# A change to a kernel

A Trainium2 kernel in Tile. Each change is traced through the code before it is run; then its result is given, and at the end why.

## The inputs

From the reference program:

~~~python
kernel_name = 'mk_decoder_preln_d4_seqx_r8_5da453'
~~~

The reference program's inputs, by name, type and shape:

~~~text
x: float32 [32, 128, 128]
ctx_1024: float32 [32, 128, 128]
mask_BxS2_ik0: int32 [32, 128]
mask_BxSxS2_fk0: float32 [32, 128, 128]
L0_attn_in_proj_w: float32 [800, 128]
L0_attn_conv_w: float32 [512, 4]
L0_attn_conv_b: float32 [512]
L0_attn_dt_bias: float32 [32]
L0_attn_A_log: float32 [32]
L0_attn_D_skip: float32 [32]
L0_attn_norm_w: float32 [256]
L0_attn_out_proj_w: float32 [128, 256]
L0_attn_ln_w: float32 [128]
L0_attn_ln_b: float32 [128]
L0_xattn_Wq1: float32 [128, 512]
L0_xattn_Wk1: float32 [128, 512]
L0_xattn_Wv1: float32 [128, 512]
L0_xattn_Wk2: float32 [128, 512]
L0_xattn_Wv2: float32 [128, 512]
L0_xattn_Wo: float32 [512, 128]
L0_xattn_bo: float32 [128]
L0_ffn_gate_w: float32 [16, 128]
L0_ffn_gate_bias: float32 [16]
L0_ffn_Wg: float32 [16, 64, 128]
L0_ffn_Wu: float32 [16, 64, 128]
L0_ffn_Wd: float32 [16, 128, 64]
L0_ffn_Ws_g: float32 [128, 128]
L0_ffn_Ws_u: float32 [128, 128]
L0_ffn_Ws_d: float32 [128, 128]
L1_attn_Wc_down: float32 [128, 64]
L1_attn_Wq_up: float32 [64, 128]
L1_attn_Wkv_up: float32 [64, 16]
L1_attn_Wc_proj: float32 [128, 128]
L1_xattn_Wq: float32 [128, 128]
L1_xattn_bq: float32 [128]
L1_xattn_Wk: float32 [128, 128]
L1_xattn_bk: float32 [128]
L1_xattn_Wv: float32 [128, 128]
L1_xattn_bv: float32 [128]
L1_xattn_Wo: float32 [128, 128]
L1_xattn_bo: float32 [128]
L1_ffn_rw1: float32 [128, 128]
L1_ffn_rb1: float32 [128]
L1_ffn_rw2: float32 [128, 8]
L1_ffn_rb2: float32 [8]
L1_ffn_ew1: float32 [8, 128, 256]
L1_ffn_eb1: float32 [8, 256]
L1_ffn_ew2: float32 [8, 256, 128]
L1_ffn_eb2: float32 [8, 128]
L2_attn_wq: float32 [128, 128]
L2_attn_bq: float32 [128]
L2_attn_wk: float32 [128, 128]
L2_attn_bk: float32 [128]
L2_attn_wv: float32 [128, 128]
L2_attn_bv: float32 [128]
L2_xattn_wq: float32 [128, 128]
L2_xattn_wk: float32 [128, 128]
L2_xattn_wv: float32 [128, 128]
L2_xattn_fc_w: float32 [128, 128]
L2_xattn_fc_b: float32 [128]
L2_xattn_rel_table: float32 [511, 16]
L2_ffn_Wr: float32 [128, 8]
L2_ffn_Wu: float32 [7, 128, 512]
L2_ffn_Wg: float32 [7, 128, 512]
L2_ffn_Wd: float32 [7, 512, 128]
L2_ffn_Wu_s: float32 [128, 512]
L2_ffn_Wg_s: float32 [128, 512]
L2_ffn_Wd_s: float32 [512, 128]
L3_attn_key_param: float32 [1, 32, 128]
L3_attn_Wq: float32 [128, 128]
L3_attn_bq: float32 [128]
L3_attn_Wk: float32 [128, 128]
L3_attn_bk: float32 [128]
L3_attn_Wv: float32 [128, 128]
L3_attn_bv: float32 [128]
L3_attn_Wo: float32 [128, 128]
L3_attn_bo: float32 [128]
L3_xattn_Wout: float32 [128, 128]
L3_xattn_bout: float32 [128]
L3_ffn_weight_q: int8 [128, 128]
L3_ffn_weight_scale: float32 [128]
L3_ffn_bias: float32 [128]
~~~

## The kernel

This version passes the check below. Parts that the changes do not touch are left out, as marked.

~~~python
from contextlib import ExitStack
import numpy as np
import concourse.bacc as bacc
import concourse.bass as bass
import concourse.tile as tile
from concourse import mybir
from concourse.bass_utils import run_bass_kernel_spmd
F32 = mybir.dt.float32
BF16 = mybir.dt.bfloat16
I32 = mybir.dt.int32
I8 = mybir.dt.int8
AF = mybir.ActivationFunctionType
ALU = mybir.AluOpType
AX = mybir.AxisListType
PSUM = bass.MemoryType.PSUM
B, S, D = 32, 128, 128
VALS = 6
CBLS = 4
HALF = B * S // 2
G = 8
J = 4
UNIT = 1536
EPS = 1e-5
# ... lines 24 to 26 left out
        self.at, self.parts, self.n = {}, [], 0
# ... lines 28 to 30 left out
        self.at[name] = (a.shape[0], self.n, a.shape[1])
# ... lines 32 to 41 left out
def constants():
# ... lines 43 to 62 left out
    c.add("nhalf", np.full((128, 4), -0.5))
# ... lines 64 to 72 left out
def layout(i):
    first, small, rows, wide = Columns(), Columns(), Columns(), Columns()
# ... lines 75 to 80 left out
    first.add("norm_w", split(i["L0_attn_norm_w"][:, None]))
# ... lines 82 to 127 left out
    units = []
    def unit(*parts):
        n = sum(a.shape[1] for a in parts)
        units.append(np.concatenate([*parts, np.zeros((128, UNIT - n), np.float32)], 1))
    unit(i["L0_xattn_Wq1"], i["L0_xattn_Wk1"], i["L0_xattn_Wk2"])
    unit(i["L0_xattn_Wv1"], i["L0_xattn_Wv2"], split(i["L0_xattn_Wo"]))
    unit(i["L0_ffn_Wg"].transpose(2, 0, 1).reshape(128, 1024))
    unit(i["L0_ffn_Wu"].transpose(2, 0, 1).reshape(128, 1024))
    unit(split(i["L0_ffn_Wd"].transpose(0, 2, 1).reshape(1024, 128)))
    up = i["L1_ffn_ew1"].transpose(1, 0, 2).reshape(128, 2048)
    down = split(i["L1_ffn_ew2"].reshape(2048, 128))
    unit(up[:, :1024])
    unit(up[:, 1024:], down[:, :512])
    unit(down[:, 512:])
    shared = (i["L2_ffn_Wu_s"], i["L2_ffn_Wg_s"], split(i["L2_ffn_Wd_s"]))
    unit(*shared)
    experts = [(i["L2_ffn_Wu"][e], i["L2_ffn_Wg"][e], split(i["L2_ffn_Wd"][e])) for e in range(7)] + [shared]
    experts = np.concatenate([np.concatenate(parts, 1) for parts in experts], 0)
    return first, small, wide, rows, np.concatenate(units, 1), experts
class Ordered:
# ... lines 148 to 151 left out
    def __getattr__(self, name):
        f = getattr(self.engine, name)
        def call(*args, **kwargs):
            d = self.made = f(*args, **kwargs)
            if self.kept:
                if self.last is not None:
# ... lines 158 to 163 left out
def program(ctx, tc, cols, x, ctxt, mask, drop, dfirst, dsmall, dwide, drows, dunits, dexperts, dconst, drel, dwq, out):
    nc = tc.nc
    V, A, T = (Ordered(tc, engine) for engine in (nc.vector, nc.scalar, nc.tensor))
    P, SY = Ordered(tc, nc.gpsimd), nc.sync
    cfirst, csmall, cwide, crows, cconst = cols
    const = ctx.enter_context(tc.tile_pool(name="const", bufs=1))
    units = ctx.enter_context(tc.tile_pool(name="units", bufs=4))
# ... lines 171 to 173 left out
    dram = ctx.enter_context(tc.tile_pool(name="dram", bufs=1, space=bass.MemoryType.DRAM))
    pp = ctx.enter_context(tc.tile_pool(name="pp", bufs=2, space=PSUM))
    def ps(shape=(128, 512), dtype=F32):
        return pp.tile(list(shape), dtype, tag="ps", name="ps", bufs=2)
# ... lines 178 to 189 left out
    def small(*shape):
        n = int(np.prod(shape))
        return sm.tile([128, *shape], F32, tag=f"s{n}", name="s", bufs=4 if n < 128 else 2)
# ... lines 193 to 195 left out
    def mm(o, lhsT, rhs, start=True, stop=True):
        T.matmul(o, lhsT=lhsT, rhs=rhs, start=start, stop=stop)
# ... lines 198 to 201 left out
    def bc(ap, axis, n):
        ap = ap.unsqueeze(axis)
        shape = list(ap.shape)
        shape[axis] = n
        return ap.to_broadcast(shape)
    turn = [0]
    def evac(o, p):
        turn[0] ^= 1
        if turn[0]:
            A.copy(o, p)
        else:
            V.tensor_copy(o, p)
    cs = const.tile([128, cconst.n], F32, name="cs")
    K = {n: cconst.view(cs, n) for n in cconst.at}
    ident = K["ident"]
    xg = []
    for i in range(G):
        t = const.tile([128, J, D], F32, name=f"x{i}")
        SY.dma_start(out=t, in_=x[i * J : i * J + J].rearrange("b s d -> s b d"))
        xg.append(t)
        if i == 0:
# ... lines 223 to 228 stand in the diff
            A.dma_start(out=wr, in_=drows)
    ws = const.tile([128, csmall.n], F32, name="ws")
    A.dma_start(out=ws, in_=dsmall)
    W0 = {n: cfirst.view(w0, n) for n in cfirst.at}
    WW = {n: cwide.view(ww, n, 128) for n in cwide.at}
    WR = {n: crows.view(wr, n) for n in crows.at}
    W = {n: csmall.view(ws, n) for n in csmall.at}
    U = {}
    def load_units(*which):
        for u in which:
            t = units.tile([128, UNIT], F32, tag="unit", name=f"u{u}")
            SY.dma_start(out=t, in_=dunits[:, u * UNIT : (u + 1) * UNIT])
            U[u] = t
    ones1 = K["ones"][0:1, :]
    ones4 = K["ones4"]
# ... lines 244 to 248 left out
    V.tensor_copy(acausal, W0["acausal"])
    flip = const.tile([128, 128], BF16, name="flip")
    V.tensor_copy(flip, W0["flip"])
# ... lines 252 to 264 left out
    def norm(src, o, by=None, by2=None):
        st, mv, rs = small(J, 6), small(J, 2), small(J)
        for j in range(J):
            V.bn_stats(st[:, j, :], src[:, j, :])
        for j in range(J):
            V.bn_aggr(mv[:, j, :], st[:, j, :])
        if by is not None:
            P.tensor_tensor(rs, mv[:, :, 1], by2, ALU.mult)
            P.tensor_scalar(rs, rs, EPS, None, ALU.add)
        else:
            P.tensor_scalar(rs, mv[:, :, 1], EPS, None, ALU.add)
        P.tensor_tensor(rs, rs, K["nhalf"], ALU.pow)
        if by is not None:
            P.tensor_tensor(rs, rs, by, ALU.mult)
        for j in range(J):
            V.tensor_scalar(o[:, j, :], src[:, j, :], mv[:, j, 0:1], rs[:, j : j + 1], ALU.subtract, ALU.mult)
    def norm_act(src, o):
        st, mv, rs, sh = small(J, 6), small(J, 2), small(J), small(J)
        for j in range(J):
            V.bn_stats(st[:, j, :], src[:, j, :])
        for j in range(J):
            V.bn_aggr(mv[:, j, :], st[:, j, :])
        V.tensor_scalar(rs, mv[:, :, 1], EPS, None, ALU.add)
        P.tensor_tensor(rs, rs, K["nhalf"], ALU.pow)
        yield
        V.scalar_tensor_tensor(sh, mv[:, :, 0], -1.0, rs, ALU.mult, ALU.mult)
        for j in range(J):
            A.activation(o[:, j, :], src[:, j, :], AF.Identity, bias=sh[:, j : j + 1], scale=rs[:, j : j + 1])
        yield
    def layernorm_act(i):
        xn = mid.tile([128, J, D], F32, tag="xn", name="xn", bufs=2)
        steps = norm_act(xg[i], xn)
# ... lines 297 to 300 left out
        transposed(xn, xnT, A.copy)
        yield xnT
    def layernorm(i, xn=None, xnT=None):
        if xn is None:
            xn = mid.tile([128, J, D], F32, tag="xn", name="xn", bufs=2)
            xnT = mid.tile([128, 512], F32, tag="xnT", name="xnT", bufs=2)
        norm(xg[i], xn)
        transposed(xn, xnT, A.copy)
        return xn, xnT
    def normed(i):
        xn = mid.tile([128, J, D], F32, tag="xn", name="xn", bufs=2)
        st, mv, rs = small(J, 6), small(J, 2), small(J)
        for j in range(J):
            V.bn_stats(st[:, j, :], xg[i][:, j, :])
        for j in range(J):
            V.bn_aggr(mv[:, j, :], st[:, j, :])
        P.tensor_scalar(rs, mv[:, :, 1], EPS, None, ALU.add)
        P.tensor_tensor(rs, rs, K["nhalf"], ALU.pow)
        for j in range(J):
            P.tensor_scalar(xn[:, j, :], xg[i][:, j, :], mv[:, j, 0:1], rs[:, j : j + 1], ALU.subtract, ALU.mult)
        return xn
    def turned_over(xn):
        xnT = mid.tile([128, 512], F32, tag="xnT", name="xnT", bufs=2)
        return transposed(xn, xnT, A.copy)
    def add_x(i, p):
        V.tensor_tensor(xg[i], xg[i], p, ALU.add)
# ... lines 327 to 333 left out
    def first_k_steps(v, e, k, sel, n):
        tile_of = bmid if n * e * e <= 512 else bbig
        gt, eq = tile_of((128, n, e, e)), tile_of((128, n, e, e))
        other, own = bc(v, 2, e), bc(v, 3, e)
# ... lines 338 to 341 left out
        tri = bc(K[f"tri{e}"], 1, n).rearrange("p a (i j) -> p a i j", i=e)
# ... lines 343 to 347 left out
        V.tensor_reduce(rank, gt, AX.X, ALU.add)
        V.tensor_scalar(sel, rank, k - 0.5, None, ALU.is_lt)
        yield
    def first_k(v, e, k, sel=None, n=J):
        sel = small(n, e) if sel is None else sel
        for _ in first_k_steps(v, e, k, sel, n):
# ... lines 354 to 360 left out
    def part_tiles():
        tiles = [sm.tile([128, J, 128], BF16, tag="cbl", name="wparts", bufs=CBLS) for _ in range(2)]
# ... lines 363 to 380 left out
    def expand_keys(w, src, bias=None):
        o = gbig((128, 4, 512))
        p, k = ps(), bmid()
        mm(p, w, src)
        if bias is None:
            A.copy(k, p)
        else:
            A.activation(k, p, AF.Identity, bias=bias)
        for n in range(4):
            P.tensor_scalar(o[:, n, :], k, K["n4"][:, n : n + 1], None, ALU.mult)
# ... lines 391 to 399 left out
    def attention16(*layers):
        held, probs, turned, outs, ahead = {}, {}, {}, {}, {}
        groups = len(layers) * G
        def scores(n):
            g, j = n // J, n % J
            _, scale, extra, _, _, rel, own = layers[g // G]
# ... lines 406 to 409 left out
            halves = [two((128, 2, 4, 128)) for _ in range(2)]
# ... lines 411 to 418 left out
            for half in range(2):
                src = halves[half].rearrange("p r n k -> p (r n) k")
                eight = slice(8 * half, 8 * half + 8)
                if rel is not None:
                    V.tensor_tensor(pr[:, eight, :], src, rel[:, eight, :], ALU.add)
                    src = pr[:, eight, :]
                sources[half] = src
                V.tensor_reduce(nm[:, eight], src, AX.X, ALU.max)
                joint = [r for r in range(2) if not own[2 * half + r]]
                if joint:
                    at = slice(4 * joint[0], 4 * joint[-1] + 4)
                    heads = slice(8 * half + at.start, 8 * half + at.stop)
                    V.tensor_tensor(pr[:, heads, :], src[:, at, :], bc(nm[:, heads], 2, 128), ALU.subtract)
                for r in range(2):
                    if own[2 * half + r]:
                        heads = slice(8 * half + 4 * r, 8 * half + 4 * r + 4)
                        V.tensor_scalar(nm[:, heads], nm[:, heads], -scale, None, ALU.mult)
            def exponentials(half):
                joint = [r for r in range(2) if not own[2 * half + r]]
                if joint:
                    heads = slice(8 * half + 4 * joint[0], 8 * half + 4 * joint[-1] + 4)
                    A.activation(pr[:, heads, :], pr[:, heads, :], AF.Exp, scale=scale)
                for r in range(2):
                    if own[2 * half + r]:
                        for k in range(4 * r, 4 * r + 4):
                            h = 8 * half + k
                            A.activation(pr[:, h], sources[half][:, k], AF.Exp, bias=nm[:, h : h + 1], scale=scale)
            return exponentials
        def transposes(n, half):
            if half == 0:
                turned[n] = bbig((128, 16, 128))
            for r in (2 * half, 2 * half + 1):
# ... lines 451 to 453 left out
                A.copy(turned[n][:, 4 * r : 4 * r + 4, :], t)
# ... lines 455 to 478 left out
        def lead():
            for _ in range(5):
# ... lines 481 to 520 left out
    def project(i, yT, wo, bo):
# ... lines 522 to 524 left out
        if bo is not None:
            P.tensor_tensor(xg[i], xg[i], bc(bo, 1, J), ALU.add)
        add_x(i, p)
    def linearT(w, src, bias=None, scale=1.0):
        p = ps()
        mm(p, w, src)
        o = gmid()
        if bias is not None:
            A.activation(o, p, AF.Identity, bias=bias, scale=scale)
        else:
            A.mul(o, p, scale)
        return o
    def head_values(src, w, bv):
        p, f = ps((128, J, 128)), bmid((128, J, 128))
        for j in range(J):
            mm(p[:, j], src[:, j * 128 : (j + 1) * 128], w)
        A.copy(f, p)
        tiles = []
        for j in range(J):
            v, fj = values_tile(), f[:, j].rearrange("p (r n e) -> p r n e", r=4, n=4)
            if bv is None:
                P.tensor_copy(diagonal(v), fj)
            else:
                P.tensor_tensor(diagonal(v), fj, bv.rearrange("p (r n e) -> p r n e", r=4, n=4), ALU.add)
            tiles.append(v)
        return lambda j, r, n: flat(tiles[j][:, r, n])
    def layer0(lead):
        na = const.tile([128, 32], F32, name="na")
# ... lines 553 to 560 stand in the diff
        for t in (*kept[0:2], more):
            P.memset(t, 0.0)
        sides = []
        for n in range(2):
            t = kept[0][:, n].rearrange("p (j s r c) -> p j s r c", j=J, s=2, r=4)
            for token, side, at in ((0, 0, 0), (64, 0, 8), (0, 1, 16)):
                one = bc(bc(ident[:, token : token + 1], 1, J), 2, 4)
                P.tensor_copy(t[:, :, side, :, at : at + 8], one.to_broadcast([128, J, 4, 8]))
            sides.append(t)
        xds = [t.rearrange("p (a n m e) -> p a n m e", a=8, n=4, m=4) for t in (kept[1][:, 0], kept[1][:, 1], more[:, 0:1024])]
        rights = [kept[2][:, n, 0:512].rearrange("p (a k) -> p a k", a=8) for n in range(2)]
        xts = [kept[2][:, n, 512:768] for n in range(2)]
        xes = [t[0:64] for t in (kept[2][:, 0, 768:1024], kept[2][:, 1, 768:1024], more[:, 1024:1280])]
        norms, zs, convs, dts, fronts, mids, sums, offs, outs, late = {}, {}, {}, {}, {}, {}, {}, {}, {}, {}
        def conv(g, c):
            p, x = ps((128, J, 128)), bmid((128, J, 128))
            mm(flat(p), W0["xbc"][:, c * 128 : (c + 1) * 128], norms[g])
            A.copy(x, p)
            yield
            o = gmid((128, J, 128))
            w = W0["cw"][:, 4 * c : 4 * c + 4]
            A.activation(o, x, AF.Identity, bias=W0["cb"][:, c : c + 1], scale=w[:, 3:4])
# ... lines 583 to 587 left out
            A.activation(x, o, AF.Tanh, scale=0.5)
            yield
            V.scalar_tensor_tensor(o, x, 1.0, o, ALU.add, ALU.mult)
            convs[g, c] = o
            yield
        def gate(g, b):
            p, z, t = ps((128, J, 128)), mid.tile([128, J, 128], F32, tag="val", name="z", bufs=VALS), bmid((128, J, 128))
            mm(flat(p), W0["zd"][:, b * 128 : b * 128 + 128], norms[g])
            A.copy(z, p)
            A.activation(t, z, AF.Tanh, scale=0.5)
            yield
# ... lines 599 to 629 stand in the diff
            xnT, side = norms[g], sides[g % 2]
            both, dA = (sm.tile([128, *shape], F32, tag=n, name=n, bufs=k) for n, shape, k in (("dts", (2, J, 32), 2), ("dA", (J, 32), 1)))
            dt, dte = both[:, 0], both[:, 1]
            p = ps((128, J, 32))
            for j in range(J):
                mm(p[:, j], xnT[:, j * 128 : (j + 1) * 128], W0["zd"][:, 256:288])
            V.tensor_tensor(dt, p, bc(WW["m_dt_bias"], 1, J), ALU.add)
            yield
            A.activation(dt, dt, AF.Tanh, scale=0.5)
            yield
            V.tensor_scalar(dt, dt, 0.0495, 0.0505, ALU.mult, ALU.add)
            V.tensor_tensor(dA, dt, bc(na, 1, J), ALU.mult)
# ... lines 642 to 648 left out
            mm(p.rearrange("p j h -> p (j h)"), W0["past64"], dA[0:64].rearrange("p j h -> p (j h)"))
# ... lines 650 to 654 left out
        def first(n):
# ... lines 656 to 661 left out
            mm(p[:, 256:320], edge, W0["fold64"])
            mm(p[:, 128:256], left, W0["upper64"])
# ... lines 664 to 668 left out
            A.copy(cbl[:, 0:320], p)
            A.activation(cbl[:, 320:384], p[:, 256:320], AF.Exp)
            P.tensor_tensor(right, bc(cbl[:, 256:320], 1, 8), bc(W0["hm24"], 2, 64), ALU.mult)
# ... lines 672 to 674 left out
            A.copy(xt, p)
            P.tensor_tensor(diagonal(xd), xt.rearrange("p (a n e) -> p a n e", a=8, n=4),
                            bc(dt[:, j, :].rearrange("p (a n) -> p a n", a=8), 3, 8), ALU.mult)
            P.tensor_tensor(xe.rearrange("p (h e) -> p h e", e=8), xt[0:64].rearrange("p (h e) -> p h e", e=8),
                            bc(dte[0:64, j, :], 2, 8), ALU.mult)
            fronts[n] = xd, xe, cbl, right
        def second(n):
            _, _, cbl, right = fronts[n]
            segs = [two((128, 2, 8, 64)) for _ in range(2)]
            for r in range(4):
                mm(segs[r // 2][:, r % 2], identb, bc(acausal, 1, 8), True, False)
# ... lines 686 to 693 left out
        def weighted(n, h):
            m = mids[n][0]
            V.tensor_tensor(m[:, h], m[:, h], bc(fronts[n][2][:, 0:64], 1, 16), ALU.mult)
        def third(n):
            i, j = n // J, n % J
            (xd, xe, cbl, _), m = fronts.pop(n), mids.pop(n)[0].rearrange("p s h q -> p (s h) q")
            if j == 0:
                sums[i] = [acc((128, 2, J, 64)) for _ in range(2)]
# ... lines 702 to 712 left out
            for b in range(2):
                mm(p[:, 1, b], K["spread"][:, 128 * b : 128 * b + 128], cbl[:, 320:384])
            A.copy(cbl[:, 128:384], p.rearrange("p s b q -> p (s b q)"))
            both = cbl[:, 128:384].rearrange("p (s b q) -> p s b q", s=2, b=2)
            V.tensor_tensor(offs[i][:, :, j], both[:, 0], both[:, 1], ALU.mult)
        def joined(g):
            ys, sq = [], []
            tile_of = gmid if g == G - 1 else bmid
            for b in range(2):
                y = tile_of((128, J, 128))
                for ch in (1, 0):
                    at = slice(64 * ch, 64 * ch + 64)
                    V.scalar_tensor_tensor(y[:, :, at], convs[g, b][:, :, at], W0["D"][:, b : b + 1], sums[g][ch][:, b], ALU.mult, ALU.add)
                ys.append(y)
            for b, y in enumerate(ys):
                V.tensor_tensor(y[:, :, 64:128], y[:, :, 64:128], offs[g][:, b], ALU.add)
                V.tensor_tensor(y, y, zs.pop((g, b)), ALU.mult)
            yield
            for y in ys:
                q = tile_of((128, J, 128))
# ... lines 733 to 758 stand in the diff
                key = what, g, *more
                if key not in late:
                    late[key] = what(g, *more)
                next(late[key], None)
        follow(T, A, V)
        go(entry, 0)
        go(entry, 0)
        go(entry, 0)
        go(entry, 1)
        go(entry, 0)
# ... lines 769 to 796 left out
        for n in range(-2, G * J):
# ... lines 798 to 806 left out
            if j == 0:
                go(decays, i + 1)
                go(joined, i - 1)
                go(gate, i, 0)
            elif j == 1:
                go(joined, i - 1)
            elif j == 2:
                go(entry, i + 3)
                go(decays, i + 2)
                go(decays, i + 2)
            elif j == 3:
                go(gate, i + 1, 1)
# ... lines 819 to 830 stand in the diff
            if 0 <= n + 1 < G * J:
                weighted(n + 1, 0)
            if 0 <= n < G * J:
                third(n)
            if 0 <= n + 1 < G * J:
                weighted(n + 1, 1)
            go_conv()
            if j == 0:
                go(joined, i - 1)
                go(entry, i + 2)
            elif j == 1:
                go(joined, i - 1)
# ... lines 843 to 851 left out
        go(joined, G - 1)
        next(lead)
        go(joined, G - 1)
        next(lead)
        go(joined, G - 1)
        follow()
        return late[joined, G - 1]
    def layer1():
        ua, ub = U[0], U[1]
        ctxs, normal, sources, keys, queries, values, probs, outs, heads = ({} for _ in range(9))
        def prepare(i, step):
# ... lines 863 to 865 left out
            else:
                transposed(ctxs.pop(i), ctxT[i], A.copy)
                sources[i] = turned_over(normal.pop(i))
                P.tensor_tensor(xg[i], xg[i], bc(WW["x0_bo"], 1, J), ALU.add)
        def project_in(n):
# ... lines 871 to 875 left out
            for w, src, o, copy in ((0, sources[i], q, A.copy), (1, sources[i], k[:, :, 0:128], V.tensor_copy),
                                    (2, ctxT[i], k[:, :, 128:256], A.copy)):
                p = ps((128, 4, 128))
                for c in range(4):
                    mm(p[:, c], ua[:, w * 512 + c * 128 : w * 512 + c * 128 + 128], src[:, at])
                copy(o, p)
            queries[n] = q
        def project_values(n):
            i, j = n // J, n % J
            values[n] = [mid.tile([128, 512], F32, tag="val", name="v", bufs=VALS) for _ in range(2)]
            for k, src in ((0, sources[i]), (1, ctxT[i])):
                p = ps()
                mm(p, src[:, j * 128 : j * 128 + 128], ub[:, k * 512 : (k + 1) * 512])
                V.tensor_copy(values[n][k], p)
        def scores(n, c2):
# ... lines 891 to 900 left out
            V.tensor_reduce(m, s.rearrange("p h c k -> p (h c) k"), AX.X, ALU.max)
            V.tensor_scalar(m, m, -0.125, None, ALU.mult)
            def exponentials():
                for half in range(2):
                    for k in range(2):
                        h = 4 * c2 + 2 * k + half
                        A.activation(pr[:, h, :], s[:, half, k, :], AF.Exp, bias=m[:, 2 * half + k : 2 * half + k + 1], scale=0.125,
                                     accum_out=den[:, h : h + 1])
            def scaled():
                four = slice(4 * c2, 4 * c2 + 4)
                V.reciprocal(nm[:, four], den[:, four])
                (V if c2 else P).tensor_tensor(pr[:, four, :], pr[:, four, :], bc(nm[:, four], 2, 256), ALU.mult)
            return exponentials, scaled
        def transposes(n, half):
# ... lines 915 to 917 left out
            for r in (2 * half, 2 * half + 1):
# ... lines 919 to 921 left out
                (V.tensor_copy if r else A.copy)(heads[n][:, 2 * r : 2 * r + 2], t)
# ... lines 923 to 969 left out
        def go_round(n, others, then):
# ... lines 971 to 980 left out
            if n < last:
# ... lines 982 to 995 left out
                if n == 2:
                    for _ in others:
# ... lines 998 to 1005 left out
    def layer2():
        wg, wu, wd = U[2], U[3], U[4]
        heads = {}
        def front(i):
# ... lines 1010 to 1014 left out
            else:
                xn = mid.tile([128, J, D], F32, tag="xn", name="xn", bufs=2)
                norm(xg[i], xn)
# ... lines 1018 to 1024 left out
            A.activation(sc, lg, AF.Tanh, scale=0.5)
            V.tensor_scalar(sc, sc, 0.5, 0.5, ALU.mult, ALU.add)
            V.tensor_tensor(sf, sc, bc(WW["gate_bias"], 1, J), ALU.add)
# ... lines 1028 to 1033 left out
            V.tensor_reduce(gs.rearrange("p j g -> p (j g)"), pairs, AX.X, ALU.max)
            gm = first_k(gs, 4, 2)
            V.tensor_scalar(gm, gm, 1.0, -NEG, ALU.subtract, ALU.mult)
            V.tensor_tensor(s4, s4, bc(gm.rearrange("p j g -> p (j g)"), 2, 4), ALU.add)
# ... lines 1038 to 1040 left out
            V.tensor_reduce(tot, sel, AX.X, ALU.add)
# ... lines 1042 to 1044 left out
            V.tensor_tensor(sel, sel, bc(tot, 2, 16), ALU.mult)
            P.tensor_tensor(xg[i], xg[i], xn, ALU.add)
            heads[i] = xnT, part_weights(wparts[i % 2], sel, 16)
            yield
        def run(then):
            pick = gmid((128, 16, 64), BF16)
            V.tensor_copy(pick, bc(picks(16), 2, 64))
# ... lines 1052 to 1054 left out
        def group(i, cwT, pick, then):
            xnT = heads.pop(i)[0]
            oT = acc()
            def up(c):
                block = slice(c * 128, (c + 1) * 128)
                pa = two()
                ph, pu = pa[:, 0], pa[:, 1]
                mm(ph, wg[:, block] if c < 8 else W["f0_sg"], xnT)
                mm(pu, wu[:, block] if c < 8 else W["f0_su"], xnT)
# ... lines 1064 to 1072 left out
            for c in range(9):
                block = slice(c * 128, (c + 1) * 128)
                nxt = up(c + 1) if c < 8 else None
                mm(oT, wd[:, block] if c < 8 else W["f0_sd"], h, c == 0, c == 8)
                h = nxt
                if c == 0 and i + 1 < G:
                    for _ in front(i + 1):
# ... lines 1080 to 1087 left out
    def layer3():
        rows, past = gmid((128, 4, 128)), sm.tile([128, 4, 128], BF16, tag="cbl", name="past", bufs=CBLS)
        _, at, n = cconst.at["causal"]
# ... lines 1091 to 1093 left out
        def extra(i, j, r):
            at = slice(32 * r, 32 * r + 32)
            return [(slice(32 * a, 32 * a + 32), identb[at, at], bc(past[at, a], 1, 4)) for a in range(4)]
        def before(i, h):
# ... lines 1098 to 1104 left out
            A.copy(lat, p[0:64, :])
# ... lines 1106 to 1118 left out
            A.copy(f, pv)
            P.tensor_copy(diagonal(v)[:, 0:J], bc(f, 2, 4))
            h["v"] = lambda j, r, n: flat(v[:, j, n])
        return before, 8**-0.5, extra, W["a1_o"], None, None, (1, 0, 0, 0)
    def layer4():
        masks = {}
        V.tensor_scalar(W["L1_xattn_bq"], W["L1_xattn_bq"], 8**-0.5, None, ALU.mult)
        def before(i, h):
# ... lines 1127 to 1138 left out
            h["v"] = head_values(ctxT[i], W["x1_Wv"], WW["L1_xattn_bv"])
        def extra(i, j, r):
            row = slice(32 * r, 32 * r + 1)
            return [(slice(0, 128), onesb[row, :], bc(masks[i][row, j * S : (j + 1) * S], 1, 4))]
        return before, 1.0, extra, W["x1_Wo"], WW["L1_xattn_bo"], None, (1, 0, 0, 0)
    def layer5():
        heads = {}
        def front(i):
# ... lines 1147 to 1149 left out
            else:
                xn = mid.tile([128, J, D], F32, tag="xn", name="xn", bufs=2)
                norm(xg[i], xn)
# ... lines 1153 to 1159 left out
            if i == 0:
                t = bmid()
                A.activation(hT, p, AF.Identity, bias=W["L1_ffn_rb1"])
                A.activation(t, hT, AF.Tanh, scale=0.5)
                yield
                V.scalar_tensor_tensor(hT, t, 1.0, hT, ALU.add, ALU.mult)
            else:
                A.activation(hT, p, AF.Silu, bias=W["L1_ffn_rb1"])
# ... lines 1168 to 1171 left out
            V.scalar_tensor_tensor(l, lg, 1.0 if i else 0.5, bc(WW["L1_ffn_rb2"], 1, J), ALU.mult, ALU.add)
            yield
            sel = first_k(l, 8, 2)
            V.tensor_reduce(m, l, AX.X, ALU.max)
            V.tensor_tensor(l, l, bc(m, 2, 8), ALU.subtract)
            A.activation(l, l, AF.Exp)
            V.tensor_tensor(sel, sel, l, ALU.mult)
            V.tensor_reduce(m, sel, AX.X, ALU.add)
            V.reciprocal(m, m)
            V.tensor_tensor(sel, sel, bc(m, 2, 8), ALU.mult)
            P.tensor_tensor(xg[i], xg[i], xn, ALU.add)
# ... lines 1183 to 1192 left out
        def lead():
            yield from front(0)
# ... lines 1195 to 1209 left out
        def group(i, wT, ups, downs, pick, eb2_parts, others):
            xnT = heads.pop(i)[0]
            oT = acc()
            def up(e):
                pw = ps()
                mm(pw, bc(pick[:, e], 1, 128), wT)
                pa = two()
                hs = []
                for c in range(2 * e, 2 * e + 2):
# ... lines 1219 to 1221 left out
                    A.activation(h, ph, AF.Silu, bias=W["f1_eb1"][:, c : c + 1])
# ... lines 1223 to 1226 left out
            for e in range(8):
# ... lines 1228 to 1231 left out
                if e == 0 and i + 1 < G:
                    for _ in front(i + 1):
# ... lines 1234 to 1243 left out
        def one_head(i):
            xn, xnT = gmid((128, J, D)), gmid()
            norm(xg[i], xn)
            yield
            transposed(xn, xnT, A.copy)
# ... lines 1249 to 1256 left out
            A.copy(v, pv)
# ... lines 1258 to 1264 left out
            V.tensor_reduce(m, s, AX.X, ALU.max)
            V.tensor_tensor(pr, s, bc(m, 2, 128), ALU.subtract)
            A.activation(pr, pr, AF.Exp, scale=128**-0.5)
            V.tensor_reduce(rec, pr, AX.X, ALU.add)
            V.reciprocal(rec, rec)
            yield
            transposed(pr, prT, A.copy)
# ... lines 1272 to 1275 left out
            for j in range(J):
                V.scalar_tensor_tensor(xg[i][:, j, :], o[:, j, :], rec[:, j : j + 1], xg[i][:, j, :], ALU.mult, ALU.add)
            yield
        return lead(), run, one_head(G - 1)
    def layer7():
        turned = gbig((128, 16, 128))
        def before(i, h):
# ... lines 1283 to 1288 left out
            h["q"] = linearT(W["x2_wq"], xnT, scale=8**-0.5)
            yield
            h["v"] = head_values(ctxT[i], W["x2_wv"], None)
        return spread_bias(turned), (before, 1.0, lambda i, j, r: (), W["x2_fc"], WW["L2_xattn_fc_b"], turned, (1, 1, 1, 0))
# ... lines 1293 to 1305 left out
    def layer8(side):
        N = G // 2
        TOKENS = (256, 128)[side]
        TILES = (HALF + 7 * (TOKENS - 1)) // TOKENS
        E = D + 1
        xs = dram.tile([TILES * TOKENS + HALF, E], F32, name=f"xs{side}", tag=f"xs{side}")
        ys = dram.tile([HALF + TILES * TOKENS, D], F32, name=f"ys{side}", tag=f"ys{side}")
# ... lines 1313 to 1315 left out
        V.tensor_scalar(number[:, 0:1], K["row"], float(rows), float(HALF), ALU.mult, ALU.add)
        V.tensor_scalar(number, K["count"][:, 0:rows], number[:, 0:1], None, ALU.add)
        part = rows // 2
        for a in range(0, rows, part):
# ... lines 1320 to 1323 left out
            if a == 0:
                SY.dma_start(out=ys[0:HALF].rearrange("(p n) d -> p n d", p=128), in_=empty[:, 0:1, 0:D].to_broadcast([128, HALF // 128, D]))
# ... lines 1326 to 1335 left out
        def ready_first(i):
            if i == 0:
                norms.update(mv=small(N, J, 2), rs=small(N, J))
            x, st, mv, rs = xg[side * N + i], small(J, 6), norms["mv"][:, i], norms["rs"][:, i]
# ... lines 1340 to 1344 left out
            P.tensor_tensor(rs, rs, K["nhalf"], ALU.pow)
        def ready_second(i):
            x, mv, rs = xg[side * N + i], norms["mv"][:, i], norms["rs"][:, i]
# ... lines 1348 to 1375 left out
        def place():
# ... lines 1377 to 1409 left out
            V.tensor_tensor(past, bc(K["count"][:, 0:TILES], 2, 7), bc(bt[:, 0:7], 1, TILES), ALU.is_ge)
            ef = small(TILES)
            V.tensor_reduce(ef, past, AX.X, ALU.add)
# ... lines 1413 to 1415 left out
        def send(c, behind=None):
            at = bass.IndirectOffsetOnAxis(ap=pos[:, c : c + 1], axis=0)
            d = P.indirect_dma_start(out=xs, out_offset=at, in_=xn_all[:, c // J, c % J, :], in_offset=None)
            if behind is not None:
# ... lines 1420 to 1423 left out
        def shared_up(i, c):
            block = slice(c * 128, (c + 1) * 128)
            pa = two()
            mm(pa[:, 0], shared8[side][:, 0:512][:, block], xnTs[i])
            mm(pa[:, 1], shared8[side][:, 512:1024][:, block], xnTs[i])
# ... lines 1429 to 1433 left out
        def shared_down(i, c):
            _, h = blocks.pop((i, c))
# ... lines 1436 to 1438 left out
            if c == 3:
                xnTs.pop(i)
                o = sums["o"] = bmid()
                A.copy(o, sums.pop(i))
# ... lines 1443 to 1448 left out
        def load(t):
            w = units.tile([128, UNIT], F32, tag="unit", name="we")
            row = nc.values_load(wrow[0:1, t : t + 1], engines=(mybir.EngineType.SP,), min_val=0, max_val=6 * 128,
                                 skip_runtime_bounds_check_because="the number of an expert is held to 0 to 6 before it is multiplied")
# ... lines 1453 to 1457 left out
            at = sm.tile([128, half], I32, tag="at", name="at", bufs=8)
            P.tensor_copy(at, xt[:, :, D].bitcast(I32))
            ins[t] = ins[t], xt, at
        def up(t):
# ... lines 1462 to 1466 left out
            A.copy(xT, p)
            hs = []
            for c2 in range(2):
                pa = two((128, 2, 2, TOKENS))
                for part in range(2):
                    for c in range(2):
                        block = slice(part * 512 + (2 * c2 + c) * 128, part * 512 + (2 * c2 + c) * 128 + 128)
                        mm(pa[:, part, c], w[:, block], xT)
# ... lines 1475 to 1479 left out
        def down(t):
# ... lines 1481 to 1486 left out
            A.copy(yt, p)
            for a in range(half):
                d = P.indirect_dma_start(out=ys, out_offset=bass.IndirectOffsetOnAxis(ap=at[:, a : a + 1], axis=0), in_=yt[:, a],
# ... lines 1490 to 1492 left out
        def collect(i):
            got = gmid((128, J, D))
            SY.dma_start(out=got, in_=ys[i * J * S : (i + 1) * J * S].rearrange("(j s) d -> s j d", s=S))
            g = side * N + i
            for j in range(J):
                V.scalar_tensor_tensor(xg[g][:, j, :], got[:, j], ww2[:, i * J + j : i * J + j + 1], xg[g][:, j, :], ALU.mult, ALU.add)
        def pieces():
            xTs, pas, hs, ps_x, ps_y, ats = {}, {}, {}, {}, {}, {}
            def early(k):
# ... lines 1502 to 1504 left out
                if 0 <= k - 1 < TILES:
                    xT = xTs[k - 1] = mid.tile([128, TOKENS], F32, tag="val", name="xT", bufs=VALS)
                    A.copy(xT, ps_x.pop(k - 1))
                if 0 <= k - 4 < TILES:
                    yt = sm.tile([128, D], F32, tag="dts", name="yt", bufs=2)
                    A.copy(yt, ps_y.pop(k - 4))
                    d = P.indirect_dma_start(out=ys, out_offset=bass.IndirectOffsetOnAxis(ap=ats.pop(k - 4), axis=0), in_=yt, in_offset=None)
                    tc.add_to_no_dep_group(f"results{side}", d.ins)
                    tc.declare_no_dep(d.ins, group=f"results{side}", reason="every row has a place of its own")
            def late(k):
# ... lines 1515 to 1521 left out
                if 0 <= k - 3 < TILES:
                    w, _ = pas.pop(k - 3)
# ... lines 1524 to 1527 left out
                if 0 <= k - 1 < TILES:
                    w, _, at = ins.pop(k - 1)
# ... lines 1530 to 1540 left out
            def early_shared(k):
# ... lines 1542 to 1544 left out
                if 0 <= k - 3 < len(blocks) and blocks[k - 3][1] == 3:
                    o = outs[k - 3] = mid.tile([128, 512], F32, tag="val", name="h", bufs=VALS)
                    A.copy(o, sums.pop(blocks[k - 3][0]))
# ... lines 1548 to 1578 left out
    def layer8_first():
        shared8[0], shared8[1] = U.pop(8), gbig((128, UNIT))
        SY.dma_start(out=shared8[1], in_=dunits[:, 8 * UNIT : 9 * UNIT])
        N = G // 2
        ready, gate, route, place, send, shared, load, rows, up, down, collect, TILES, _ = layer8(0)
        ready2, gate2, route2, place2, send2, shared2, load2, rows2, *_, pieces = layer8(1)
# ... lines 1585 to 1594 left out
        for k in range(len(blocks) + 2):
# ... lines 1596 to 1598 left out
            if not placed:
                for _ in range(2):
                    placed = placed or next(routing, routing) is routing
# ... lines 1602 to 1605 left out
            if placed:
                for _ in range(1 + k % 2):
# ... lines 1608 to 1612 left out
            if k > 1 and blocks[k - 2][2] == 3:
                f, i, _ = blocks[k - 2]
# ... lines 1615 to 1627 left out
        for _ in route2():
# ... lines 1629 to 1631 left out
        for t in range(TILES):
# ... lines 1633 to 1640 left out
            if t == 0:
                for _ in place2():
                    pass
            for _ in range(1 + t % 2 if t else 0):
# ... lines 1645 to 1650 left out
    def layer9():
# ... lines 1652 to 1654 left out
        A.activation(kf, p[:, 0:32], AF.Identity, bias=W["L3_attn_bk"])
        kb = const.tile([128, 16, 32], F32, name="kb")
        V.tensor_tensor(kb, bc(kf, 1, 16), bc(K["hm16"], 2, 32), ALU.mult)
        kf4 = const.tile([128, 4, 32], F32, name="kf4")
        V.tensor_copy(kf4, bc(kf, 1, 4))
# ... lines 1660 to 1663 left out
        for c in range(4):
            V.tensor_tensor(vb[:, c], p[:, 32 * c : 32 * c + 32].rearrange("p (h e) -> p h e", h=4), bc(K["m4"], 2, 8), ALU.mult)
        zs, ordered = {}, {}
        def scores(i):
            steps = norm_turned(i, WW["L3_attn_bo"])
# ... lines 1669 to 1686 left out
        def sort(i, n):
# ... lines 1688 to 1691 left out
            if d < p:
                A.copy(b[:, :, 0:d], a[:, :, 0:d])
                A.copy(b[:, :, 2 * p - d :], a[:, :, 2 * p - d :])
# ... lines 1695 to 1700 left out
        def attend(i):
            z, top, sTs, aTs = zs[i], ordered[i], {}, {}
            def turn_top(c):
# ... lines 1704 to 1707 left out
                A.activation(sTs[c], t, AF.Identity, bias=K["minus"])
            def lower(c):
                tau, m, sT = small(J, 4), acc((128, J, 4, 32)), sTs.pop(c)
                for j in range(J):
                    mm(m[:, j].rearrange("p h k -> p (h k)"), sT[:, j * 128 : (j + 1) * 128], K["means"])
                V.tensor_reduce(tau, m, AX.X, ALU.max)
                part = z[:, :, c * 128 : c * 128 + 128].rearrange("p j (h k) -> p j h k", k=32)
                P.tensor_tensor(part, part, bc(tau, 3, 32), ALU.subtract)
# ... lines 1716 to 1743 left out
            A.copy(yT, yT_ps)
            yield
            by = yT.rearrange("p (n l) -> p l n", l=16)
            rows = gbig((32, 16, 16, 8))
            for c in range(0, 4, 2):
                t = two((32, 8, 128))
                for n in range(8):
                    T.transpose(t[:, n, :], by[:, 4 * c + n, :], ident)
                A.copy(rows[:, :, 4 * c : 4 * c + 8, :], t.rearrange("p l (h e) -> p h l e", h=16))
# ... lines 1753 to 1757 left out
            for j in range(J):
                A.copy(yT[:, j], t[:, :, j])
# ... lines 1760 to 1773 left out
        for _ in range(5):
# ... lines 1775 to 1780 left out
        for _ in range(3):
            one_more((step,))
        ran = total - len(rest)
        def go(key):
            f, i = key
            if key not in done:
                done[key] = f(i)
            next(done[key], None)
# ... lines 1789 to 1800 left out
        for slot, (i, n, todo) in enumerate(schedule):
# ... lines 1802 to 1817 left out
    def norm_turned(i, bo):
        xn, xnT = (mid.tile(shape, F32, tag=tag, name=tag, bufs=2) for shape, tag in (([128, J, D], "xn"), ([128, 512], "xnT")))
        steps = norm_act(xg[i], xn)
# ... lines 1821 to 1823 left out
        P.tensor_tensor(xg[i], xg[i], bc(bo, 1, J), ALU.add)
        yield
        transposed(xn, xnT, A.copy)
        yield xnT
    def layer10(i):
# ... lines 1829 to 1831 left out
        steps = norm_turned(i, WW["L3_xattn_bout"])
# ... lines 1833 to 1844 left out
        V.tensor_reduce(m, s, AX.X, ALU.max)
        V.tensor_scalar(m, m, -1.0 / 32, None, ALU.mult)
        yield
        for half in range(2):
            for j in (2 * half, 2 * half + 1):
                A.activation(pr[:, j], s[:, j], AF.Exp, bias=m[:, j : j + 1], scale=1.0 / 32, accum_out=den[:, j : j + 1])
# ... lines 1851 to 1855 left out
        transposed(pr, prT, A.copy)
# ... lines 1857 to 1862 left out
        A.copy(yT, o)
# ... lines 1864 to 1867 left out
        for j in range(J):
            V.scalar_tensor_tensor(xg[i][:, j, :], p[:, j, :], rec[:, j : j + 1], xg[i][:, j, :], ALU.mult, ALU.add)
        yield
    def layer11(i):
        rnd = 1.5 * 2.0**23
        E = P if i < G - 1 else V
        xn = mid.tile([128, J, D], F32, tag="xn", name="xn", bufs=2)
        steps = norm_act(xg[i], xn)
# ... lines 1876 to 1878 left out
        P.tensor_tensor(xg[i], xg[i], bc(WW["qbias"], 1, J), ALU.add)
        yield
        am, inv = small(J), small(J)
        V.tensor_reduce(am, xn, AX.X, ALU.max, apply_absolute_value=True)
# ... lines 1883 to 1892 left out
        for j in range(J):
            T.transpose(t[:, j * 128 : (j + 1) * 128], qb[:, j, :], identb)
        qT = gmid((128, 512), BF16)
        A.copy(qT, t)
        yield
        p = ps((128, J, 128))
        o = bmid((128, J, D))
        for j in range(J):
            mm(p[:, j, :], qT[:, j * 128 : (j + 1) * 128], wq)
        for j in range(J):
            V.scalar_tensor_tensor(o[:, j, :], p[:, j, :], am[:, j : j + 1], WW["qscale"], ALU.mult, ALU.mult)
        V.tensor_tensor(xg[i], xg[i], o, ALU.add)
        SY.dma_start(out=out[i * J : i * J + J].rearrange("b s d -> s b d"), in_=xg[i])
        yield
    load_units(0, 1, 2, 3, 4)
    SY.dma_start(out=wq8, in_=dwq)
    lead1, run1 = layer1()
    rest0 = layer0(lead1)
    load_units(5)
    lead2, run2 = layer2()
    run1(rest0, lead2)
    load_units(6, 7)
    lead3, run3 = attention16(layer3(), layer4())
    run2(lead3)
    lead5, run5, last6 = layer5()
    run3(iter(()), lead5)
    load_units(8)
    bias7, layer = layer7()
    lead7, run7 = attention16(layer)
    run5(bias7, lead7)
    run7(last6, iter(()))
    layer8_first()
    layer9()
def kernel(**inputs):
    i = {k: np.asarray(v) for k, v in inputs.items()}
    first, small, wide, rows, units, experts = layout(i)
    const = constants()
    arrays = {
# ... lines 1931 to 1938 left out
        "units": units,
# ... lines 1940 to 1955 left out
~~~

## The check

Each version is built for the chip and then run in the instruction-level simulator with its race detector on. The run must end, and the outputs must be finite and agree with the reference within bounds. A version can fail by a data race, a semaphore race, a deadlock, NaN or inf, wrong values, a read of memory that it has not written, or a refusal by the build. The simulator fills memory that was never written with NaN and refuses most reads of bytes that still belong to an earlier tile. Tile gives a tile its slot at its first write; tiles of one tag take their slots in the order in which the code first writes them, while other ready work may be reordered; a deadlock over slots is found when the kernel is built. The race detector takes semaphore waits and drains, with what follows from them, as order. Queue order serves between TensorE's matmuls and transposes, except in the row-tile case below; on another engine it does not order a compute instruction's write after an earlier compute instruction's read, whatever the distance. It also counts as data races, when nothing orders them, two engines on one PSUM bank and 32-partition quadrant, reads included; two matmuls from different row tiles of one tiling mode into one bank and quadrant; and two Pool instructions in which different Q7 cores both read or both write the same 16 partitions, the cores being counted from each operand's start partition. A wait on an engine's compute instruction covers its earlier compute instructions. Most reads of SBUF or PSUM bytes last written under another tensor's name are refused, padding included.

## Change 1, to the kernel above

~~~diff
--- before.py
+++ after.py
@@ -223,6 +223,7 @@
             SY.dma_start(out=cs, in_=dconst)
             w0 = units.tile([128, cfirst.n], F32, tag="unit", name="w0")
             A.dma_start(out=w0, in_=dfirst)
+            wo0 = units.tile([128, 2, 2, 128], F32, tag="unit", name="wo0")
             ww = const.tile([128, cwide.n], F32, name="ww")
             A.dma_start(out=ww, in_=dwide.to_broadcast([128, cwide.n]))
             wr = const.tile([1, crows.n], F32, name="wr")
@@ -553,8 +554,12 @@
         A.activation(na, WW["m_A_log"], AF.Exp)
         V.tensor_scalar(na, na, -1.0, None, ALU.mult)
         for b in range(2):
-            block = W0["out"][:, b * 128 : b * 128 + 128]
-            V.tensor_scalar(block, block, W0["norm_w"][:, b : b + 1], None, ALU.mult)
+            mean, block, weighed = small(1), wo0[:, 0, b], wo0[:, 1, b]
+            V.tensor_scalar(block, W0["out"][:, b * 128 : b * 128 + 128], W0["norm_w"][:, b : b + 1], None, ALU.mult)
+            V.tensor_reduce(mean, block, AX.X, ALU.add)
+            V.tensor_scalar(mean, mean, -1.0 / 128, None, ALU.mult)
+            V.tensor_scalar(block, block, mean[:, 0:1], None, ALU.add)
+            V.tensor_tensor(weighed, block, WW["m_ln_w"], ALU.mult)
         V.tensor_scalar(W0["D"], W0["D"], 0.25, None, ALU.mult)
         kept = [gbig((128, 2, 1024)) for _ in range(3)]
         more = bbig()
@@ -599,31 +604,28 @@
             V.scalar_tensor_tensor(z, t, 1.0, z, ALU.add, ALU.mult)
             zs[g, b] = z
             yield
-        def normalize(src, o, by=None, by2=None):
-            st, mv, rs, sh = small(J, 6), small(J, 2), small(J), small(J)
+        def normalize(src, o):
+            st, mv, kinds = small(J, 6), small(J, 2), small(4, J)
+            rs, sh, more = (kinds[:, k] for k in range(3))
             for j in range(J):
                 V.bn_stats(st[:, j, :], src[:, j, :])
             for j in range(J):
                 V.bn_aggr(mv[:, j, :], st[:, j, :])
-            if by is not None:
-                V.tensor_tensor(rs, mv[:, :, 1], by2, ALU.mult)
-                V.tensor_scalar(rs, rs, EPS, None, ALU.add)
-            else:
-                V.tensor_scalar(rs, mv[:, :, 1], EPS, None, ALU.add)
+            V.tensor_scalar(rs, mv[:, :, 1], EPS, None, ALU.add)
             P.tensor_tensor(rs, rs, K["nhalf"], ALU.pow)
             yield
-            if by is not None:
-                V.tensor_tensor(rs, rs, by, ALU.mult)
             V.scalar_tensor_tensor(sh, mv[:, :, 0], -1.0, rs, ALU.mult, ALU.mult)
+            V.tensor_scalar(more, rs, 1.0, None, ALU.add)
             yield
             for j in range(J):
                 A.activation(o[:, j, :], src[:, j, :], AF.Identity, bias=sh[:, j : j + 1], scale=rs[:, j : j + 1])
             yield
+            for j in range(J):
+                A.activation(src[:, j, :], src[:, j, :], AF.Identity, bias=sh[:, j : j + 1], scale=more[:, j : j + 1])
         def entry(g):
             xn = mid.tile([128, J, D], F32, tag="xn", name="xn", bufs=2)
-            for _ in normalize(xg[g], xn):
-                yield
-            P.tensor_tensor(xg[g], xg[g], xn, ALU.add)
+            yield from normalize(xg[g], xn)
+            P.tensor_tensor(xg[g], xg[g], bc(WW["m_ln_b"], 1, J), ALU.add)
             norms[g] = transposed(xn, mid.tile([128, 512], F32, tag="xnT", name="xnT", bufs=2), A.copy)
             yield
         def decays(g):
@@ -733,26 +735,35 @@
                 A.activation(q, y, AF.Square)
                 sq.append(q)
             yield
-            op, msp = ps((128, J, 128)), ps((128, J))
-            for j in range(J):
-                for b in range(2):
-                    mm(op[:, j], ys[b][:, j], W0["out"][:, b * 128 : b * 128 + 128], b == 0, b == 1)
+            rs, r2, op, msp = small(J), small(J), ps((128, J, 128)), ps((128, J))
             for j in range(J):
                 for b in range(2):
                     mm(msp[:, j : j + 1], sq[b][:, j], K["ones"][:, 0:1], b == 0, b == 1)
-            ln = tile_of((128, J, 128))
-            A.copy(ln, op)
-            if g < G - 1:
-                yield
-            rs, r2 = small(J), small(J)
+            for j in range(J):
+                for b in range(2):
+                    mm(op[:, j], ys[b][:, j], wo0[:, 0, b], b == 0, b == 1)
             V.tensor_scalar(rs, msp, 1.0 / 256, 1e-5, ALU.mult, ALU.add)
             V.reciprocal(r2, rs)
             P.tensor_tensor(rs, rs, K["nhalf"], ALU.pow)
-            for _ in normalize(ln, ln, rs, r2):
+            if g < G - 1:
                 yield
-            P.tensor_tensor(ln, ln, bc(WW["m_ln_w"], 1, J), ALU.mult)
-            P.tensor_tensor(xg[g], xg[g], bc(WW["m_ln_b"], 1, J), ALU.add)
-            P.tensor_tensor(xg[g], xg[g], ln, ALU.add)
+            st, mv, var = small(J, 6), small(J, 2), small(J)
+            for j in range(J):
+                V.bn_stats(st[:, j, :], op[:, j, :])
+            for j in range(J):
+                V.bn_aggr(mv[:, j, :], st[:, j, :])
+            op, ln = ps((128, J, 128)), tile_of((128, J, 128))
+            for j in range(J):
+                for b in range(2):
+                    mm(op[:, j], ys[b][:, j], wo0[:, 1, b], b == 0, b == 1)
+            A.copy(ln, op)
+            V.tensor_tensor(var, mv[:, :, 1], r2, ALU.mult)
+            V.tensor_scalar(var, var, EPS, None, ALU.add)
+            P.tensor_tensor(var, var, K["nhalf"], ALU.pow)
+            yield
+            V.tensor_tensor(rs, rs, var, ALU.mult)
+            for j in range(J):
+                V.scalar_tensor_tensor(xg[g][:, j, :], ln[:, j, :], rs[:, j : j + 1], xg[g][:, j, :], ALU.mult, ALU.add)
             yield
         def go(what, g, *more):
             if 0 <= g < G:
@@ -819,12 +830,10 @@
                 go(entry, i + 3)
             if 0 <= n + 1 < G * J:
                 second(n + 1)
-            if j == 1:
-                go(joined, i - 1)
             go_conv()
             if 0 <= n + 1 < G * J:
                 exponentials(n + 1)
-            if j < 2:
+            if j == 0:
                 go(joined, i - 1)
             elif j == 3:
                 go(entry, i + 3)
~~~

### Trace

**Step 1. The hunks.**
- H1: new tile `wo0`, [128,2,2,128] fp32 (2 KiB per partition), pool `units`, tag "unit", `bufs=4`, declared after `w0`.
- H2 (`layer0` head): the in-place scaling of `W0["out"]` becomes VectorE writes into `wo0[:,0,b]` (centred) and `wo0[:,1,b]` (times `m_ln_w`); new `small(1)`, tag "s1".
- H3: `normalize` loses `by`; `rs, sh, more` are views of `small(4, J)`, tag "s16"; four new activations rewrite `src` in place after the last yield; `entry` adds `m_ln_b` on Pool.
- H4 (`joined`): `msp` matmuls come first, `op` uses `wo0[:,0,b]`, `bn_stats` reads PSUM, a second `op` (tag "ps") uses `wo0[:,1,b]`, final update on VectorE; fewer yields.
- H5: two `go(joined, i - 1)` calls removed at j == 1.

**Step 2. Who holds the four "unit" slots?** A slot is taken at the first write, in code order. The writes in code order:
- `A.dma_start(out=w0, in_=dfirst)`;
- `load_units(0, 1, 2, 3, 4)`: u0, u1, u2, u3, u4;
- then `layer1()`, then `layer0(lead1)`, where `wo0` is first written: `V.tensor_scalar(block, W0["out"][...], W0["norm_w"][...], None, ALU.mult)`.

The `tile()` call in H1 stands second, but it reserves nothing. The write order is w0, u0, u1, u2, u3, u4, wo0.
Slots 1 to 4 go to w0, u0, u1, u2. u3 needs the first release, u4 the second, and wo0, seventh in line, the third.

**Step 3. When is each holder released?**
- w0: read throughout layer 0 (`W0["xbc"]`, `W0["zd"]`, `W0["D"]` in `joined`), and now also by the very instruction that first writes `wo0`. It cannot be free before `wo0` has a slot.
- u0 (`ua`): read in `project_in` by `mm(p[:, c], ua[...], src[:, at])`, with `sources[i] = turned_over(normal.pop(i))`. Its last reader serves group 7.
- u1 (`ub`): read in `project_values` with `sources[i]`, likewise through group 7.
- u2 (`wg`): read in layer 2's `up`, on `xnT` normalised from `xg[i]`.

The line that fills `normal` is left out; `normed(i)` reads `xg[i]`, and the residual structure (`P.tensor_tensor(xg[i], xg[i], bc(WW["x0_bo"]...` in the same `prepare`) places it after layer 0's update of `xg[i]`. That update is `V.scalar_tensor_tensor(xg[g][:, j, :], ln[:, j, :], ...)`, where `ln` is copied from `op`, and `op` comes from `mm(op[:, j], ys[b][:, j], wo0[:, 1, b], ...)`.

**Step 4. Does any release avoid `wo0`?** In the passing version the queue drains: u3 waits for w0, released at the end of layer 0, which needs no further "unit" tile; u4 waits for u0 or u1 at the end of layer 1. SP's u3 DMA is simply placed late.
Now the chain is:
1. `wo0`'s first write follows u3's and u4's first writes and needs a slot of its own: three releases among w0, u0, u1, u2 (u3 and u4 are read in layer 2).
2. w0's release needs the write of `wo0` itself, and all `joined(g)`.
3. u0, u1, u2 need `xg` after `joined`, which needs `wo0` written.

Zero releases are possible, three are needed. Even if `wo0` could pass u3 and u4, all four slots are held by w0, u0, u1, u2, whose writes precede it, and none frees. No line closes this: it is a cycle over slots on every schedule, found when the kernel is built.

**Step 5. H2 operands.** `block` is [128,128] SBUF; `mean` is [128,1], written by `tensor_reduce` before its reads. `WW["m_ln_w"]` is a view of `ww`, broadcast to 128 partitions by DMA; it was used as `bc(..., 1, J)` against [128,J,128], so it is [128,128] and matches `block`. `wo0[:,0,b]` and `wo0[:,1,b]` are both written for b = 0, 1, covering all 512 columns. Tag "s1" with `bufs=4` has two tiles here. The space growth is a few hundred bytes at most; `wo0` is smaller than a 6 KiB unit slot. All operands are legal on VectorE.

**Step 6. H3 values.** Old: x + xn = x + x·rs − mean·rs. New: `src·more + sh` with `more = rs + 1`, `sh = −mean·rs`, gives x·(rs+1) − mean·rs, the same. The write to `o` precedes the in-place rewrite, both ScalarE, tracked by Tile on `xg[g]`. `kinds[:, 3]` is never written and never read. The local `more` shadows layer 0's `more` only inside `normalize`. Three yields remain in `normalize`, plus one in `entry`: four steps as before. Adding `m_ln_b` in `entry` is sound because `xn` is already formed and `joined` only adds to `xg[g]`.

**Step 7. H4 values.** y·W' with each row of W' centred over its 128 output columns has zero mean per token, and the same variance. Old: (op − mean)·rs·(var·r2 + EPS)^−0.5·w + b. New: `var = (mv1·r2 + EPS)^−0.5`, `rs *= var`, `ln = y·(W'·w)`, `xg += ln·rs`. These agree up to rounding.

**Step 8. H4 PSUM, tag "ps", two slots.** First writes: `msp`, `op`, second `op`. `msp` is released after `V.tensor_scalar(rs, msp, ...)`, before the yield, so the second `op` can take it. The first `op` is now held across the yield until `bn_stats`, leaving one slot for the work between; previously `A.copy(ln, op)` freed it before the yield and `msp` was the tile held across. The count held is one in both. Groups within a bank: j = 0 opens (b=0) and closes (b=1) before j = 1 starts, so no group's bits are cleared mid-way; the Trainium skill's page "PSUM — Partial Sum Buffer" says a start clears bits, not data. `op` is [128,4,128] fp32, 2 KiB, one bank. VectorE reads one tile and ScalarE the other, in different banks.

**Step 9. H5 step counts.** Old yields for g < 7: two, plus one, plus three, plus one = 7. Old calls: j=0: 3 (early, middle, late); j=1: 4; total 7. New yields: after `ys`, after `sq`, `g < G - 1`, after `var`, final = 5. New calls: j=0: 3; j=1: early and late, 2; total 5, matching. For g = 7: three calls run through `ys`, `sq`, and up to the yield after `var`; the rest goes to `run1` as `rest0`, whose consumption is partly left out. Fewer steps remain than before, which suffices if extra `next` calls carry a default; that line is left out.

**Step 10. Weighing.** The arithmetic, operands, PSUM use and generator counts of steps 5 to 9 hold on the printed lines. The slot cycle of step 4 is certain: `wo0` is first written after five unit loads into a four-slot tag, and every holder's release depends on `wo0`. It is met at build time, before any simulation could show another fault. The forecast is a deadlock found by the build.

Verdict before the run: it deadlocks (chance of passing: 4 in 100).

### Result

The version deadlocked.

~~~text
DeadlockException: Deadlock detected!
Tile u3_126 (needed by I-127, InstDMACopy from kernel.py::241) is waiting for a slot of tag 'unit' of pool 'units' (bufs=4); all of that tag's slots are held by u0_120, u1_122, u2_124, w0_79.
If the tiles on a line above must be live at the same time, raise bufs= for their tag or give some of them another tag.
  line 1961, in kernel: with tile.TileContext(nc) as tc, ExitStack() as ctx:
~~~

## Trying a fix

Step 4 found this cycle. The message shows its first link: `u3_126` waits at line 241 while `w0_79`, `u0_120`, `u1_122` and `u2_124` hold all four `unit` slots. The seventh writer, `wo0`, needs a slot before any of them can be released, so its first write must come before `u2`'s.

~~~diff
--- before.py
+++ after.py
@@ -1914,9 +1914,9 @@
         SY.dma_start(out=out[i * J : i * J + J].rearrange("b s d -> s b d"), in_=xg[i])
         yield
-    load_units(0, 1, 2, 3, 4)
+    load_units(0, 1)
     SY.dma_start(out=wq8, in_=dwq)
     lead1, run1 = layer1()
     rest0 = layer0(lead1)
-    load_units(5)
+    load_units(2, 3, 4, 5)
     lead2, run2 = layer2()
     run1(rest0, lead2)
~~~

The first writes become `w0`, `u0`, `u1`, `wo0`, so none waits. `u2` and `u3` take the slots that layer 0 releases, `u4` and `u5` those of `u0` and `u1`; `layer2()` reads `U` only afterwards. No space is added, and the live set of later layers is unchanged. The remaining risk is an earlier use of `U[2]` to `U[4]` in a left-out line, or a small-tile or PSUM fault that the deadlock hid. Passing is likely. Chance of passing: 86 in 100.

The patched version passed the check.

The run confirms that the build finds slots and the simulator's checks pass; it was not run on a chip. The patch cures the fault for the check and keeps the whole change, but `u2`, which had a slot from the start, now waits for layer 0's last use of `w0` or `wo0`, so that early load is given up. "must come before `u2`'s" holds only while `wo0` keeps tag "unit"; another tag would also do, given space.

## Why change 1 failed

Tiles of one tag take their slots at their first writes, in code order, and a tile beyond `bufs` needs the release of an earlier one. If every such release depends on the waiting tile, no schedule exists. The first rule is in the check's description; the dependencies come from the kernel's lines.

Before the change `W0["out"]` was scaled in place, so layer 0 needed no further slot and could release `w0` to the waiting load.

Here `wo0` comes behind `u3` and `u4` in the order of first writes, and the release of each of the four holders depends on `wo0`. That order and these dependencies close the cycle, and the build stops.

On a chip. The build stops while the instructions are being ordered, so no program exists and nothing reaches a chip.

The trace in hindsight. Steps 2 and 4 decided the case, and they hold. Step 3 rested on the left-out line that fills `normal`; the message agrees with that inference but does not prove it, since it lists holders and not their readers. Step 4's "SP's u3 DMA is simply placed late" was a guess about the scheduler. Step 9 counted printed lines only. The patched version differs only in where the loads stand, so its pass settles for the check the doubt about `rest0` and the matters of steps 5 to 8.

To carry over. When a change adds a tile to a pool tag, list the tag's tiles by first write rather than by `tile()` call. Then check, for each tile beyond `bufs`, that enough earlier holders can be released without that tile or one first written after it.
